# A six-slot split ring for quarters 1 to 3 of the second layer, with the lookahead and step constants moved to match

A Trainium2 kernel in raw Bass, reviewed for correctness before it was run.

## The reference

~~~python
import numpy as np
import jax
import jax.numpy as jnp
def _softmax(x, axis=-1):
    return jax.nn.softmax(x, axis=axis)
def _gelu(x):
    return jax.nn.gelu(x, approximate=True)
def _silu(x):
    return jax.nn.silu(x)
def _sigmoid(x):
    return jax.nn.sigmoid(x)
def _layernorm(x, axis=-1, eps=1e-05):
    m = jnp.mean(x, axis=axis, keepdims=True)
    v = jnp.var(x, axis=axis, keepdims=True)
    return (x - m) / jnp.sqrt(v + eps)
def _scatter_add(tgt, idx, src, axis=0):
    return tgt.at[idx].add(src)
def _segment_sum(src, seg, n):
    return jax.ops.segment_sum(src, seg, n)
kernel_name = 'mk_adj_resnorm_d2_adj_r2_710379'
def setup_inputs(seed: int=0):
    np.random.seed(seed)
    _w = jnp.asarray
    def _rec_inputs():
        import jax
        import jax.numpy as jnp
        _gk = jax.random.key(seed)
        x = -0.0005207 + 1.001 * jax.random.normal(jax.random.fold_in(_gk, 1), (4096, 128), jnp.float32)
        _a = jax.random.bernoulli(jax.random.fold_in(_gk, 2), 0.000488281, (4096, 4096))
        _a = jnp.logical_or(_a, jnp.swapaxes(_a, -1, -2))
        _a = jnp.logical_or(_a, jnp.eye(4096, dtype=bool))
        _af = _a.astype(jnp.float32)
        _af = _af * jax.random.uniform(jax.random.fold_in(_gk, 3), (4096, 4096), jnp.float32, 0.05, 1)
        adj = _af
        return (x, adj)
    x, adj = _rec_inputs()
    def _L0_gnn_setup():
        import jax, jax.numpy as jnp
        import numpy as np
        N = 4096
        D = 128
        L = 3
        def _cxin_conv(x, a, eps, W, b):
            ax = a @ x
            h = ax + (1.0 + eps[0]) * ax
            for i in range(L):
                h = jax.nn.relu(h @ W[i].T + b[i])
            return h
        key = jax.random.key(seed)
        ks = jax.random.split(key, 8)
        s = 1.0 / np.sqrt(D)
        return {'x1': jax.random.normal(ks[0], (N, D), jnp.float32), 'x2': jax.random.normal(ks[1], (N, D), jnp.float32), 'G1': jax.random.uniform(ks[2], (N, N), jnp.float32), 'G2': jax.random.uniform(ks[3], (N, N), jnp.float32), 'eps1': jnp.zeros((1,), jnp.float32), 'eps2': jnp.zeros((1,), jnp.float32), 'W1': jax.random.normal(ks[4], (L, D, D), jnp.float32) * s, 'b1': jnp.zeros((L, D), jnp.float32), 'W2': jax.random.normal(ks[5], (L, D, D), jnp.float32) * s, 'b2': jnp.zeros((L, D), jnp.float32), 'Wm': jax.random.normal(ks[6], (D, 2 * D), jnp.float32) * (1.0 / np.sqrt(2 * D)), 'bm': jnp.zeros((D,), jnp.float32)}
    _L0_gnn_all = _L0_gnn_setup()
    _L0_gnn_in = {k: v for k, v in _L0_gnn_all.items() if k in ('x2', 'eps1', 'eps2', 'W1', 'b1', 'W2', 'b2', 'Wm', 'bm')}
    del _L0_gnn_all
    def _L1_gnn_setup():
        import jax, jax.numpy as jnp
        import numpy as np
        N, F_IN, F_OUT = (4096, 128, 128)
        key = jax.random.key(seed)
        k1, k2, k3, k4 = jax.random.split(key, 4)
        X = jax.random.normal(k1, (N, F_IN), dtype=jnp.float32)
        A = jax.random.uniform(k2, (N, N), dtype=jnp.float32)
        W = jax.random.normal(k3, (F_OUT, F_IN), dtype=jnp.float32) * (1.0 / np.sqrt(F_IN))
        b = jax.random.normal(k4, (F_OUT,), dtype=jnp.float32) * 0.01
        return {'X': X, 'A': A, 'W': W, 'b': b}
    _L1_gnn_all = _L1_gnn_setup()
    _L1_gnn_in = {k: v for k, v in _L1_gnn_all.items() if k in ('W', 'b')}
    del _L1_gnn_all
    return {'x': x, 'adj': adj, 'L0_gnn_x2': _L0_gnn_in['x2'], 'L0_gnn_eps1': _L0_gnn_in['eps1'], 'L0_gnn_eps2': _L0_gnn_in['eps2'], 'L0_gnn_W1': _L0_gnn_in['W1'], 'L0_gnn_b1': _L0_gnn_in['b1'], 'L0_gnn_W2': _L0_gnn_in['W2'], 'L0_gnn_b2': _L0_gnn_in['b2'], 'L0_gnn_Wm': _L0_gnn_in['Wm'], 'L0_gnn_bm': _L0_gnn_in['bm'], 'L1_gnn_W': _L1_gnn_in['W'], 'L1_gnn_b': _L1_gnn_in['b']}
def reference(x, adj, L0_gnn_x2, L0_gnn_eps1, L0_gnn_eps2, L0_gnn_W1, L0_gnn_b1, L0_gnn_W2, L0_gnn_b2, L0_gnn_Wm, L0_gnn_bm, L1_gnn_W, L1_gnn_b):
    import jax
    import jax.numpy as jnp
    def _L0_gnn_ref(x1, x2, G1, G2, eps1, eps2, W1, b1, W2, b2, Wm, bm):
        import jax, jax.numpy as jnp
        import numpy as np
        N = 4096
        D = 128
        L = 3
        def _cxin_conv(x, a, eps, W, b):
            ax = a @ x
            h = ax + (1.0 + eps[0]) * ax
            for i in range(L):
                h = jax.nn.relu(h @ W[i].T + b[i])
            return h
        out1 = _cxin_conv(x1, G1, eps1, W1, b1)
        out2 = _cxin_conv(x2, G2, eps2, W2, b2)
        merged = jnp.concatenate((out1, out2), axis=1)
        return merged @ Wm.T + bm
    def _L1_gnn_ref(X, A, W, b):
        import jax, jax.numpy as jnp
        import numpy as np
        N, F_IN, F_OUT = (4096, 128, 128)
        A_hat = A + jnp.eye(A.shape[0], dtype=A.dtype)
        deg = jnp.sum(A_hat, axis=1)
        d = jnp.where(deg > 0, jax.lax.rsqrt(deg), 0.0)
        A_norm = d[:, None] * A_hat * d[None, :]
        out = A_norm @ X
        out = out @ W.T + b
        return out
    x = _layernorm(x + _L0_gnn_ref(x, L0_gnn_x2, adj, adj, L0_gnn_eps1, L0_gnn_eps2, L0_gnn_W1, L0_gnn_b1, L0_gnn_W2, L0_gnn_b2, L0_gnn_Wm, L0_gnn_bm), axis=-1)
    x = _layernorm(x + _L1_gnn_ref(x, adj, L1_gnn_W, L1_gnn_b), axis=-1)
    return x
_drawn_inputs = setup_inputs
def setup_inputs(seed=0):
    import zlib
    import numpy as np
    out = dict(_drawn_inputs(seed))
    spreads = {'L0_gnn_b1': (0.0, 0.1), 'L0_gnn_b2': (0.0, 0.1), 'L0_gnn_bm': (0.0, 0.1)}
    factors = {'L1_gnn_b': 6.937}
    for name, (base, spread) in spreads.items():
        noise = np.random.default_rng([zlib.crc32(name.encode()), seed]).standard_normal(out[name].shape)
        drawn = base * np.exp(spread * noise) if base else spread * noise
        out[name] = jnp.asarray(drawn.astype(out[name].dtype))
    for name, factor in factors.items():
        out[name] = (out[name] * factor).astype(out[name].dtype)
    return out
~~~

## The kernel before

This version passed the check below.

Parts that the change does not touch are left out, as marked.

~~~python
from contextlib import ExitStack
import concourse.bass as bass
from concourse import mybir
F32 = mybir.dt.float32
F32R = mybir.dt.float32r
ALU = mybir.AluOpType
ACT = mybir.ActivationFunctionType
P = 128
N = 4096
QUARTERS = 4
QW = N // QUARTERS
KB = QW // P
HB = KB // 2
JB = N // P
PAIRS = JB // 2
CW = 512
CH = QW // CW
M = 2 * CH
LAYERS = 3
RAW = 4
RAW2 = 4
SPLIT = 4
LN_EPS = 1e-5
LAST = QUARTERS - 1
QUADS = tuple((0, 1, LAST * 2 + c) + tuple(m for m in range(2, JB // 4) if m != LAST * 2 + c) for c in range(CH))
HALF_UNITS = JB // CH
EXTRA = JB - 2
TW = CW // 2
TAIL = ((0, 4), (4, 6), (6, 8))
TINY = 1.1754944e-38
W1_AT = 0
W2_AT = W1_AT + LAYERS * P
WM_AT = W2_AT + LAYERS * P
WO_AT = WM_AT + 2 * P
BM_AT = WO_AT + P
BO_AT = BM_AT + P
B1_AT = BO_AT + P
B2_AT = B1_AT + LAYERS
EPS_AT = B2_AT + LAYERS
PARAMS = EPS_AT + 2
PE_DENSE = ({3: 0, 5: 1, 8: 2}, {1: 0, 3: 1, 5: 2})
PE_MERGE = (10, 7)
PE_PROJECT = 1
ACT_EVACUATE = 2
ACT_RELU = tuple({k + SPLIT: l for k, l in plan.items()} for plan in PE_DENSE)
DVE_RESIDUAL = tuple(k + SPLIT for k in PE_MERGE)
STATISTICS = (2, 4)
TB = 32
GROUPS = P // TB
DVE_AGGREGATE = tuple(k + 1 + KB // s for k, s in zip(DVE_RESIDUAL, STATISTICS))
DVE_TURN = (5, 4)
DVE_BASE = (10, 7)
DVE_SHIFT = tuple(k + 2 for k in DVE_AGGREGATE)
ACT_NORM = (22, 18)
ACT_COPY_AY = 1
DVE_MAKE_Y = (KB + 4, 2 * KB + 4, 3 * KB + 4, 22)
ACT_ROUND_Y = tuple(k + 1 for k in DVE_MAKE_Y)
DVE_SPLIT_Y = tuple(k + 2 for k in DVE_MAKE_Y)
AHEAD = 3
DVE_RESIDUAL2 = PE_PROJECT + SPLIT
DVE_STATISTICS2 = DVE_RESIDUAL2 + KB
DVE_AGGREGATE2 = DVE_STATISTICS2 + KB // 2
DVE_SHIFT2 = DVE_AGGREGATE2 + 3
ACT_NORM2 = DVE_SHIFT2 + 2
X_PIECES = [(0, 0, 2), (0, 2, 4), (0, 4, KB), (1, 0, KB), (2, 0, KB), (3, 0, KB)]
X_PIECE_AT = {KB * q + k: i for i, (q, k, _) in enumerate(X_PIECES)}
X_AFTER = {1: 1, 3: 2, 7: 3, 12: 4, 20: 5}
def build(nc, a_t, x12, params, out):
    with ExitStack() as ctx:
        def sb(name, shape, dt=F32):
            return ctx.enter_context(nc.sbuf_tensor(name, shape, dt))
        def sem(name):
            return ctx.enter_context(nc.semaphore(name))
        x1hi = sb("x1hi", [P, QUARTERS, QW], F32R)
        x1lo = sb("x1lo", [P, QUARTERS, QW], F32R)
        with ExitStack() as first_use:
            x2s = first_use.enter_context(nc.sbuf_tensor("x2s", [P, QUARTERS, 2, QW], F32R))
            hlo = first_use.enter_context(nc.sbuf_tensor("hlo", [P, M, CW], F32R))
        raw2 = sb("raw2", [P, RAW2, 2, QW])
        yt = sb("yt", [P, KB, P])
        outn = sb("outn", [P, QW])
        with ExitStack() as first_layer:
            rowsum = first_layer.enter_context(nc.sbuf_tensor("rowsum", [P, QW], F32))
            turned = first_layer.enter_context(nc.sbuf_tensor("turned", [P, QW], F32))
        alo_extra = sb("alo_extra", [P, JB - EXTRA, QW], F32R)
        x2hi, x2lo = x2s[:, :, 0, :], x2s[:, :, 1, :]
        xn = sb("xn", [P, QUARTERS, QW])
        raw = sb("raw", [P, RAW, 2, QW])
        ahi = sb("ahi", [P, SPLIT, QW], F32R)
        alo = sb("alo", [P, SPLIT, QW], F32R)
        h = sb("h", [P, M, CW])
        hhi = sb("hhi", [P, M, CW], F32R)
        rowsum_all = sb("rowsum_all", [P, QW])
        partial = sb("partial", [P, QW // TB])
        own = sb("own", [P, QW // TB])
        degree = sb("degree", [P, KB])
        my_group = sb("my_group", [P, QW // TB])
        same_place = sb("same_place", [P, P])
        xb = sb("xb", [P, KB, P])
# ... lines 100 to 115 left out
        ps = [ctx.enter_context(nc.psum_tensor(f"ps{i}", [P, CW], F32)) for i in range(M)]
        pd = ctx.enter_context(nc.psum_tensor("pd", [P, M, CW], F32))
        merged = pd[:, 0:2, :].rearrange("p c (k d) -> p (c k) d", d=P)
        merged_last = lambda k: pd[:, 1 + k // TAIL[2][0], (k % 4) * P:(k % 4 + 1) * P] if k >= HB else merged[:, k, :]
        totals = pd[:, 2, 0:QW // TB]
        params_in = sem("params_in")
        x_in = [sem(f"x_in{i}") for i in range(len(X_PIECES))]
# ... lines 123 to 175 left out
        wlo_ready = sem("wlo_ready")
        as_f32 = lambda ap: ap.bitcast(F32)
        def wait(eng, s, value):
            if not isinstance(value, int) or value > 0:
                eng.wait_ge(s, value)
        x_hi_parts = (x1hi, x2hi)
        x_lo_parts = (x1lo, x2lo)
        block_of = lambda t, j: t[:, j // KB, (j % KB) * P:(j % KB + 1) * P]
        def raw_tile(layer, n):
            p = n // 2
            if layer == 0:
                return raw[:, p % RAW, n % 2, :]
            p %= RAW + RAW2
            return raw[:, p, n % 2, :] if p < RAW else raw2[:, p - RAW, n % 2, :]
        def wait_raw1(eng, q, n):
            s, turn = n // 2 % (RAW + RAW2), n // 2 // (RAW + RAW2)
            per_quarter = 16 * PAIRS // (RAW + RAW2)
            if s < RAW:
                eng.wait_ge(raw_in[s], q * per_quarter + 16 * (QUARTERS * PAIRS // RAW + turn + 1))
            else:
                eng.wait_ge(raw2_in[s - RAW], q * per_quarter + 16 * (turn + 1))
        def unit(n):
            c, i = n // HALF_UNITS, n % HALF_UNITS
            return c, 4 * QUADS[c][i // 2] + 2 * (i % 2)
        def wait_unit(eng, n):
            s, turn = n // 2 % (RAW + RAW2), n // 2 // (RAW + RAW2)
            if n % 2 == 0:
                eng.wait_ge(unit_in[s], 16 * (turn + 1))
            else:
                wait_raw1(eng, LAST, n)
        def squares_of(n):
            c, j = unit(n)
            k = j - LAST * KB - c * KB // CH
            return [t * CW + (k + t) * P for t in range(2)] if 0 <= k < KB // CH else []
        def identities_last(n):
            return LAST * KB + sum(len(squares_of(i)) for i in range(n + 1))
        def ring_hi(n, last):
            if last and n >= EXTRA:
                m = 2 * (n - EXTRA)
                return hhi[:, m:m + 2, :].rearrange("p m w -> p (m w)")
            return ahi[:, n % SPLIT, :]
        def ring_lo(n, last):
            if last and n >= EXTRA:
                return alo_extra[:, n - EXTRA, :]
            return alo[:, n % SPLIT, :]
        def identities(q, n):
            return q * KB + min(max(n - q * KB + 1, 0), KB)
        def bias_rows(at):
            return par[:, at:at + P].rearrange("p (o d) -> p o d", o=1).to_broadcast([P, KB, P])
        def quarter(t, q):
            if isinstance(q, int):
                return t[:, q, :].rearrange("p (k d) -> p k d", d=P)
            return t[:, bass.ds(q, 1), :].rearrange("p o (k d) -> p (o k) d", d=P)
        block = ctx.enter_context(nc.Block())
        @block.sync
        def _(sp):
            def load_x(i):
# ... lines 233 to 241 left out
            for c in range(CH):
                cols = slice(c * CW, (c + 1) * CW)
                sp.dma_start(raw[:, 0, 0, cols], a_t[0][:, 0, cols]).then_inc(half_in[c], 16)
            sp.dma_start(raw[:, 0, 1], a_t[0][:, 1]).then_inc(raw_in[0], 16)
# ... lines 246 to 252 left out
            def load(dst, p):
                src = a_t[p] if isinstance(p, int) else a_t[bass.ds(p, 1)].rearrange("o p t i -> (o p) t i")
                return sp.dma_start(dst, src)
            def load0(g, s):
                sp.wait_ge(raw_used, g * RAW + (s + 1 - RAW))
                load(raw[:, s], g * RAW + s).then_inc(raw_in[s], 16)
            def load2(g):
                sp.wait_ge(block_used, (QUARTERS - 1) * JB + (g + 1) * KB)
                load(raw2[:, g], RAW + g).then_inc(raw2_in[g], 16)
            groups = QUARTERS * PAIRS // RAW
            for g in (1, 2):
                for s in range(RAW):
                    load0(g, s)
                load_x(3 + g)
            with sp.Fori(3, groups - 1) as g:
                for s in range(RAW):
                    load0(g, s)
# ... lines 270 to 280 left out
            turns = groups * RAW // (RAW + RAW2)
            with sp.Fori(1, turns - turns // QUARTERS) as g:
                for s in range(RAW + RAW2):
                    sp.wait_ge(lo_ready, g * (2 * (RAW + RAW2)) + (QUARTERS * JB + 2 * (s + 1 - RAW - RAW2)))
                    dst, landed = (raw[:, s], raw_in[s]) if s < RAW else (raw2[:, s - RAW], raw2_in[s - RAW])
                    load(dst, g * (RAW + RAW2) + s).then_inc(landed, 16)
            for m in range(PAIRS):
                s, c = m % (RAW + RAW2), m // (PAIRS // CH)
                pair = LAST * PAIRS + 2 * QUADS[c][m % (PAIRS // CH)]
                sp.wait_ge(lo_ready, QUARTERS * JB + 2 * (LAST * PAIRS + m + 1 - RAW - RAW2))
                dst, landed = (raw[:, s], raw_in[s]) if s < RAW else (raw2[:, s - RAW], raw2_in[s - RAW])
                for r, done in enumerate((unit_in[s], landed)):
                    sp.dma_start(dst[:, r, :].rearrange("p (t w) -> p t w", w=CW),
                                 a_t[pair + r][:, :, c * CW:(c + 1) * CW]).then_inc(done, 16)
            for g, (k0, k1) in enumerate(TAIL):
                sp.wait_ge(tail_ready[g], 1)
                sp.dma_start(out[LAST][:, k0 * P:k1 * P], outn[:, k0 * P:k1 * P]).then_inc(tail_written, 16)
            sp.wait_ge(tail_written, 16 * len(TAIL))
        @block.tensor
        def _(pe):
            def products(q, layer, n, stationary, first_wait):
                at = q * JB + (layer * QUARTERS * JB + n + 1)
                banks = [(b, c) for b in range(len(stationary)) for c in range(CH)]
                hi = [ahi[:, n % SPLIT, c * CW:(c + 1) * CW] for c in range(CH)]
                lo = [alo[:, n % SPLIT, c * CW:(c + 1) * CW] for c in range(CH)]
                first = isinstance(at, int) and at == 1
                if not first:
                    wait(pe, hi_ready, at)
                    wait(pe, lo_ready, at)
                if n in (0, JB - 1):
                    order = [(b, c, k) for b, c in banks for k in range(3)]
                else:
                    order = [(b, c, k) for b in range(len(stationary)) for k in range(3) for c in range(CH)]
                for b, c, k in order:
                    whi, wlo = stationary[b]
                    w, a = ((whi, hi), (whi, lo), (wlo, hi))[k]
                    bank = b * CH + c
                    if n == 0 and k == 0:
                        first_wait(bank)
                        if first and b == 0:
                            pe.wait_ge(lo_half if c == 0 else lo_ready, 1)
                    mm = pe.matmul(ps[bank][:, :], block_of(w, n), a[c],
                                   start=(n == 0 and k == 0), stop=(n == JB - 1 and k == 2))
                    if n == JB - 1 and k == 2 and (b, c) != banks[-1]:
                        mm.then_inc(ay_done if layer else ax_done, 1)
                mm.then_inc(block_used, 1)
            def dense(q, l, plan):
                for m in range(M):
                    if plan == 0:
                        wait(pe, hlo_ready, q * (LAYERS * M) + (M * l + m + 1))
                        passes = ((whi, hhi), (whi, hlo), (wlo, hhi))
                    else:
                        wait(pe, h_ready, q * (4 * M) + (M * l + m + 1))
                        passes = ((par, h),)
                    at = (W1_AT, W2_AT)[m // CH] + l * P
                    for k, (w, a) in enumerate(passes):
                        mm = pe.matmul(pd[:, m, :], w[:, at:at + P], a[:, m, :], start=(k == 0),
                                       stop=(k == len(passes) - 1))
                    mm.then_inc(dense_done, 1)
            def merge(q):
                wait(pe, h_ready, q * (4 * M) + 4 * M)
                wait(pe, partial_ready, q + 1)
                pe.matmul(totals, same_place[:, :], partial[:, :], start=True, stop=True, skip_group_check=True)
                for k in range(KB):
                    for b in range(2):
                        mm = pe.matmul(merged[:, k, :], h[:, CH * b + k // 4, (k % 4) * P:(k % 4 + 1) * P],
                                       par[:, WM_AT + b * P:WM_AT + (b + 1) * P],
                                       start=(k % 4 == 0 and b == 0), stop=(k % 4 == 3 and b == 1),
                                       skip_group_check=True)
                mm.then_inc(merge_done, 1)
            def mlp_step(q, n, plan):
# ... lines 352 to 359 left out
            def layer0_quarter(q, before):
                def empty(bank):
                    if before is not None:
                        wait(pe, h_ready, before * (4 * M) + (bank + 1))
                for n in range(JB):
                    if before is None and n in X_PIECE_AT:
                        pe.wait_ge(x_split, 2 * (X_PIECE_AT[n] + 1))
                    products(q, 0, n, ((x1hi, x1lo), (x2hi, x2lo)), empty)
                    if before is not None:
                        mlp_step(before, n, 0)
            def project(q, chunks=CH, blocks=range(KB)):
                wait(pe, ay_copied, q * CH + chunks)
                pe.wait_ge(z_ready, q + QUARTERS)
                for k in blocks:
                    to, first = (merged_last(k), blocks[0]) if q is LAST else (merged[:, k, :], k - k % 4)
                    mm = pe.matmul(to, h[:, k // 4, (k % 4) * P:(k % 4 + 1) * P],
                                   par[:, WO_AT:WO_AT + P], start=(k == first),
                                   stop=(k % 4 == 3 or k == blocks[-1]), skip_group_check=True)
                mm.then_inc(project_done, 1)
            def unit_products(n, cols, open_bank, bank, opens, closes):
                c, j = unit(n)
                hi, lo = ring_hi(n, True), ring_lo(n, True)
                for t in range(2):
                    at = slice(t * CW + cols.start, t * CW + cols.stop)
                    for k, (w, a) in enumerate(((x1hi, hi), (x1lo, hi), (x1hi, lo))):
                        if open_bank and t == 0 and k == 2:
                            pe.wait_ge(lo_ready, (QUARTERS + LAST) * JB + n + 1)
                        mm = pe.matmul(bank, block_of(w, j + t), a[:, at], start=(n == opens and t == 0 and k == 0),
                                       stop=(n == closes and t == 1 and k == 2), skip_group_check=True)
                return mm
            def last_quarter():
                for n in range(JB - SPLIT):
                    c = n // HALF_UNITS
                    pe.wait_ge(hi_ready, (QUARTERS + LAST) * JB + n + 1)
                    if n % HALF_UNITS == 0:
                        pe.wait_ge(ay_copied, (LAST - 1) * CH + c + 1)
                    mm = unit_products(n, slice(0, CW), True, ps[c][:, :], c * HALF_UNITS, (c + 1) * HALF_UNITS - 1)
                    mm.then_inc(block_used, 1)
                    if n == PE_PROJECT:
                        project(LAST - 1)
                    if n == HALF_UNITS + PE_PROJECT + 2:
                        project(LAST, 1, range(KB // CH))
                for half in range(2):
                    for n in range(JB - SPLIT, JB):
                        if half == 0:
                            pe.wait_ge(hi_ready, (QUARTERS + LAST) * JB + n + 1)
                        mm = unit_products(n, slice(half * TW, (half + 1) * TW), half == 0, ps[1 + half][:, 0:TW],
                                           (None, JB - SPLIT)[half], JB - 1)
                        if half:
                            mm.then_inc(block_used, 1)
                            if n == JB - SPLIT + 1:
                                project(LAST, 2, range(*TAIL[1]))
                    if half == 0:
                        mm.then_inc(ay_done, 1)
            def layer1_quarter(q, before):
                def empty(bank):
                    if before is None:
                        wait(pe, h_ready, (QUARTERS - 1) * 4 * M + bank + 1)
                    else:
                        wait(pe, ay_copied, before * CH + (bank + 1))
                for n in range(JB):
                    if before is None and n % KB == 0:
                        pe.wait_ge(y_ready, n // KB + 1)
                    products(q, 1, n, ((x1hi, x1lo),), empty)
                    if before is None:
                        mlp_step(QUARTERS - 1, n, 1)
                    elif n == PE_PROJECT:
                        project(before)
            layer0_quarter(0, None)
            pe.wait_ge(const_ready, 2 + GROUPS)
            pe.wait_ge(params_in, 16)
            pe.wait_ge(wlo_ready, 1)
            with pe.Fori(1, QUARTERS) as q:
                layer0_quarter(q, q - 1)
            layer1_quarter(0, None)
            with pe.Fori(1, QUARTERS - 1) as q:
                layer1_quarter(q, q - 1)
            last_quarter()
            pe.wait_ge(ay_added, 1)
            project(LAST, 3, range(*TAIL[2]))
        @block.scalar
        def _(act):
            def round_x(i):
                q, k0, k1 = X_PIECES[i]
                act.wait_ge(x_in[i], 16)
                for b in range(2):
                    act.activation(x_hi_parts[b][:, q, k0 * P:k1 * P], xn[:, 2 * (q % 2) + b, k0 * P:k1 * P],
                                   ACT.Copy).then_inc(x_hi, 1)
            def round_a(q, layer, n):
                p = n // 2
                if layer == 0:
                    start = isinstance(q, int) and q == 0 and p < RAW
                    if start and n == 0:
                        for c in range(CH):
                            act.wait_ge(half_in[c], 16)
                            act.activation(ahi[:, 0, c * CW:(c + 1) * CW], raw[:, 0, 0, c * CW:(c + 1) * CW],
                                           ACT.Copy).then_inc((hi_half, hi_ready)[c], 1)
                        return
                    if start and n % 2 == 0:
                        act.wait_ge(even_in[p], 16)
                    elif n % 2 == 0 or start:
                        act.wait_ge(raw_in[p % RAW], q * (16 * PAIRS // RAW) + 16 * (p // RAW + 1))
                else:
                    if q == LAST:
                        wait_unit(act, n)
                        if squares_of(n):
                            act.wait_ge(identity_added, identities_last(n))
                    else:
                        if n % 2 == 0:
                            wait_raw1(act, q, n)
                        if n // KB == q:
                            act.wait_ge(identity_added, identities(q, n))
                last = layer == 1 and q == LAST
                if not (last and n >= EXTRA):
                    wait(act, block_used, q * JB + (layer * QUARTERS * JB + n + 1 - SPLIT))
                act.activation(ring_hi(n, last), raw_tile(layer, n), ACT.Copy).then_inc(hi_ready, 1)
            def round_h(q, l, m):
                wait(act, h_ready, q * (4 * M) + (M * l + m + 1))
                act.activation(hhi[:, m, :], h[:, m, :], ACT.Copy).then_inc(hhi_ready, 1)
            def evacuate(q):
                for m in range(M):
                    if m < M - 1:
                        wait(act, ax_done, q * (M - 1) + (m + 1))
                    else:
                        wait(act, block_used, q * JB + JB)
                    act.activation(h[:, m, :], ps[m][:, :], ACT.Identity,
                                   scale=gain[:, m // CH:m // CH + 1]).then_inc(h_ready, 1)
            def relu(q, l, plan):
                for m in range(M):
                    wait(act, dense_done, q * (LAYERS * M) + (M * l + m + 1))
                    at = (B1_AT, B2_AT)[m // CH] + l
                    act.activation(h[:, m, :], pd[:, m, :], ACT.Relu,
                                   bias=par[:, at:at + 1]).then_inc(h_ready, 1)
                    if plan == 0 and l < LAYERS - 1:
                        round_h(q, l + 1, m)
            def normalise(done, dst, ready, blocks):
# ... lines 496 to 501 left out
            def mlp_step(q, n, plan):
                if n == ACT_EVACUATE:
                    evacuate(q)
                if plan == 0 and n in (ACT_EVACUATE + 1, ACT_EVACUATE + 2):
                    for m in range(CH):
                        round_h(q, 0, CH * (n - ACT_EVACUATE - 1) + m)
                if n in ACT_RELU[plan]:
                    relu(q, ACT_RELU[plan][n], plan)
                at, size = ACT_NORM[plan], 2
                if at <= n < at + KB // size:
                    if isinstance(q, int):
                        to = lambda k: xn[:, q, k * P:(k + 1) * P]
                    else:
                        to = lambda k: xn[:, bass.ds(q, 1), k * P:(k + 1) * P].rearrange("p o d -> p (o d)")
                    normalise(q + 1, to, xn_ready, range(size * (n - at), size * (n - at + 1)))
            def round_y(g):
                act.wait_ge(yt_ready, g + 1)
                act.wait_ge(block_used, (QUARTERS - 1) * JB + KB * (g + 1))
                act.activation(x1hi[:, g, :], yt[:, :, :].rearrange("p k d -> p (k d)"),
                               ACT.Copy).then_inc(yhi_ready, 1)
            def copy_ay(q):
                for c in range(CH):
                    if c < CH - 1:
                        wait(act, ay_done, q * (CH - 1) + (c + 1))
                    else:
                        wait(act, block_used, q * JB + (QUARTERS * JB + JB))
                    act.activation(h[:, c, :], ps[c][:, :], ACT.Copy).then_inc(ay_copied, 1)
            to_outn = lambda k: outn[:, k * P:(k + 1) * P]
            def finish(q, k):
# ... lines 531 to 536 left out
            def layer0_quarter(q, before):
                for n in range(JB):
                    round_a(q, 0, n)
                    if before is not None:
                        mlp_step(before, n, 0)
                    elif n in X_AFTER:
                        round_x(X_AFTER[n])
                    if q is QUARTERS - 1 and n in ACT_ROUND_Y[:QUARTERS - 1]:
                        round_y(ACT_ROUND_Y.index(n))
            def layer1_quarter(q, before):
                for n in range(JB):
                    round_a(q, 1, n)
                    if before is None:
                        mlp_step(QUARTERS - 1, n, 1)
                        if n == ACT_ROUND_Y[QUARTERS - 1]:
                            round_y(QUARTERS - 1)
                    else:
                        if n == ACT_COPY_AY:
                            copy_ay(before)
                        if ACT_NORM2 <= n < ACT_NORM2 + KB // 2:
                            finish(before, 2 * (n - ACT_NORM2))
                        if n == ACT_NORM2 + KB // 2:
                            store(before)
                        if q == LAST and n == HALF_UNITS + SPLIT - 1:
                            act.wait_ge(block_used, (QUARTERS + LAST) * JB + HALF_UNITS)
                            act.activation(h[:, 0, :], ps[0][:, :], ACT.Copy).then_inc(ay_copied, 1)
            round_x(0)
            layer0_quarter(0, None)
            act.wait_ge(params_in, 16)
            act.wait_ge(gain_ready, 1)
            act.activation(whi[:, :], par[:, 0:WM_AT], ACT.Copy).then_inc(whi_ready, 1)
            with act.Fori(1, QUARTERS - 1) as q:
                layer0_quarter(q, q - 1)
            layer0_quarter(QUARTERS - 1, QUARTERS - 2)
            layer1_quarter(0, None)
            for q in range(1, QUARTERS):
                layer1_quarter(q, q - 1)
            act.wait_ge(ay_done, LAST + 1)
            act.activation(h[:, 1, 0:TW], ps[1][:, 0:TW], ACT.Copy).then_inc(ay_copied, 1)
            act.activation(h[:, 1, TW:CW], ps[1][:, TW:CW], ACT.Copy).then_inc(ay_copied, 1)
            act.wait_ge(out_written, 16 * LAST)
            for g in range(2):
# ... lines 579 to 584 left out
        def _(dve):
            def split_x(i):
                q, k0, k1 = X_PIECES[i]
                for b in range(2):
                    dve.wait_ge(x_hi, 2 * i + b + 1)
                    dve.tensor_tensor(x_lo_parts[b][:, q, k0 * P:k1 * P], xn[:, 2 * (q % 2) + b, k0 * P:k1 * P],
                                      as_f32(x_hi_parts[b][:, q, k0 * P:k1 * P]), ALU.subtract).then_inc(x_split, 1)
            def split_a(q, layer, n):
                if layer == 0 and n == 0 and isinstance(q, int) and q == 0:
                    for c in range(CH):
                        dve.wait_ge((hi_half, hi_ready)[c], 1)
                        dve.tensor_tensor(alo[:, 0, c * CW:(c + 1) * CW], raw[:, 0, 0, c * CW:(c + 1) * CW],
                                          as_f32(ahi[:, 0, c * CW:(c + 1) * CW]),
                                          ALU.subtract).then_inc((lo_half, lo_ready)[c], 1)
                    return
                last = layer == 1 and q == LAST
                wait(dve, hi_ready, q * JB + (layer * QUARTERS * JB + n + 1))
                dve.tensor_tensor(ring_lo(n, last), raw_tile(layer, n),
                                  as_f32(ring_hi(n, last)), ALU.subtract).then_inc(lo_ready, 1)
            def sum_rows(q, n):
                tile = raw_tile(0, n)
                if n == 1:
                    wait(dve, raw_used, q * PAIRS)
                    dve.tensor_tensor(rowsum[:, :], raw[:, 0, 0, :], tile, ALU.add).then_inc(raw_used, 1)
                elif n % 2 == 0 and n:
                    wait(dve, raw_used, q * PAIRS + n // 2)
                    dve.tensor_tensor(rowsum[:, :], rowsum[:, :], tile, ALU.add).then_inc(rowsum_step, 1)
                elif n % 2:
                    wait(dve, rowsum_step, q * (PAIRS - 1) + n // 2)
                    to = rowsum_all if n == JB - 1 else rowsum
                    dve.tensor_tensor(to[:, :], rowsum[:, :], tile, ALU.add).then_inc(raw_used, 1)
            def split_h(q, l, m):
                wait(dve, hhi_ready, q * (LAYERS * M) + (M * l + m + 1))
                dve.tensor_tensor(hlo[:, m, :], h[:, m, :], as_f32(hhi[:, m, :]),
                                  ALU.subtract).then_inc(hlo_ready, 1)
            def residual_base(q):
                dve.tensor_tensor(xb[:, :, :], as_f32(quarter(x1hi, q)), as_f32(quarter(x1lo, q)),
                                  ALU.add).then_inc(xb_step, 1)
            def residual_bias(q):
# ... lines 624 to 655 left out
            def statistics_taken(done):
                wait(dve, stats_step, done)
            def aggregate(blocks=range(KB), last=None):
                for k in blocks:
                    i = dve.bn_aggr(mv[:, k, :], stats[:, k, :])
# ... lines 661 to 707 left out
            def split_y(g):
                dve.wait_ge(yhi_ready, g + 1)
                dve.tensor_tensor(quarter(x1lo, g), yt[:, :, :], as_f32(quarter(x1hi, g)),
                                  ALU.subtract).then_inc(y_ready, 1)
                dve.tensor_tensor(quarter(xn, g), quarter(xn, g), bias_rows(BO_AT), ALU.add).then_inc(base_ready, 1)
            def y_step(n, quarters):
                for g in quarters:
                    if n == DVE_MAKE_Y[g]:
                        make_y(g)
                    if n == DVE_SPLIT_Y[g]:
                        split_y(g)
            def add_identity(q, n):
                wait_raw1(dve, q, n)
                k = n % KB
                square = raw_tile(1, n)[:, k * P:(k + 1) * P]
                dve.tensor_tensor(square, square, identity[:, :], ALU.add).then_inc(identity_added, 1)
            def add_identities_last(n):
                wait_unit(dve, n)
                for at in squares_of(n):
# ... lines 727 to 740 left out
            def finish_step(q, n):
                if 0 <= n - DVE_RESIDUAL2 < KB:
                    k = n - DVE_RESIDUAL2
                    residual2(q, 0, (k,), KB - 1)
                if 0 <= n - DVE_STATISTICS2 < KB // 2:
# ... lines 746 to 754 left out
            def layer0_quarter(q, before):
                for n in range(JB):
                    if before is not None and n == DVE_AGGREGATE[0]:
                        statistics_taken(before * KB + KB)
                    split_a(q, 0, n)
                    sum_rows(q, n)
                    if before is not None:
                        mlp_step(before, n, 0)
                    elif n in X_AFTER:
                        split_x(X_AFTER[n])
                    if q is QUARTERS - 1:
                        y_step(n, range(QUARTERS - 1))
                        if n + AHEAD >= JB:
                            add_identity(0, n + AHEAD - JB)
            def layer1_quarter(q, before):
                for n in range(JB):
                    if before is None and n == DVE_AGGREGATE[1]:
                        statistics_taken(QUARTERS * KB)
                    elif before is not None and n == DVE_AGGREGATE2:
                        statistics_taken((before + QUARTERS + 1) * KB)
                    split_a(q, 1, n)
                    if before is None:
                        mlp_step(QUARTERS - 1, n, 1)
                        y_step(n, (QUARTERS - 1,))
                    else:
                        finish_step(before, n)
                    if q == LAST:
                        if n + AHEAD < JB and squares_of(n + AHEAD):
                            add_identities_last(n + AHEAD)
                    elif (n + AHEAD) // KB == q:
                        add_identity(q, n + AHEAD)
            split_x(0)
            layer0_quarter(0, None)
            dve.wait_ge(const_ready, 2 + GROUPS)
            dve.wait_ge(params_in, 16)
            dve.tensor_scalar(gain[:, :], par[:, EPS_AT:EPS_AT + 2], 1.0, 1.0, ALU.add, ALU.add).then_inc(gain_ready, 1)
            dve.wait_ge(whi_ready, 1)
            dve.tensor_tensor(wlo[:, :], par[:, 0:WM_AT], as_f32(whi[:, :]), ALU.subtract).then_inc(wlo_ready, 1)
            with dve.Fori(1, QUARTERS - 1) as q:
                layer0_quarter(q, q - 1)
            layer0_quarter(QUARTERS - 1, QUARTERS - 2)
            layer1_quarter(0, None)
            for q in range(1, QUARTERS):
                layer1_quarter(q, q - 1)
            for g, (k0, k1) in enumerate(TAIL):
                if g == 2:
                    dve.wait_ge(ay_copied, LAST * CH + 3)
                    dve.wait_ge(block_used, 2 * QUARTERS * JB)
                    dve.tensor_tensor(h[:, 1, TW:CW], ps[2][:, 0:TW], h[:, 1, TW:CW], ALU.add).then_inc(ay_added, 1)
                residual2(LAST, g, range(k0, k1), k1 - 1, k0)
                if g == 2:
# ... lines 806 to 816 left out
            for k in range(*TAIL[2]):
                i = dve.tensor_scalar(outn[:, k * P:(k + 1) * P], z[:, k, :], mv[:, k, 0:1], rstd[:, k:k + 1],
                                      ALU.subtract, ALU.mult)
            i.then_inc(tail_ready[2], 1)
        @block.gpsimd
# ... lines 822 to 852 left out
_OUT = (N, P)
def kernel(**inputs):
# ... lines 855 to 876 left out
    aps = [nc.dram_tensor(k, v.shape, F32, kind="ExternalInput").ap() for k, v in arrays.items()]
    out = nc.dram_tensor("out", (QUARTERS, P, QW), F32, kind="ExternalOutput").ap()
# ... lines 879 to 882 left out
~~~

## The change

In the second layer the buffers `hhi` and `alo_extra` are idle from quarter 1 on, so the ring of rounded and remainder tiles grows from four slots to six for quarters 1, 2 and 3. `slot`, `ring_hi`, `ring_lo` and `used_ahead` replace the special case for the last two units. ScalarE and VectorE can then run further ahead of TensorE across a quarter boundary. The copy of the accumulated banks, the projection, the residual steps and the identity additions move later or further ahead to suit, and TensorE's loop over quarters 1 and 2 is unrolled so that the slots are known at build time.

~~~diff
--- before.py
+++ after.py
@@ -19,13 +19,13 @@
 LAYERS = 3
 RAW = 4
 RAW2 = 4
 SPLIT = 4
+SPLIT2 = SPLIT + 2
 LN_EPS = 1e-5
 LAST = QUARTERS - 1
 QUADS = tuple((0, 1, LAST * 2 + c) + tuple(m for m in range(2, JB // 4) if m != LAST * 2 + c) for c in range(CH))
 HALF_UNITS = JB // CH
-EXTRA = JB - 2
 TW = CW // 2
 TAIL = ((0, 4), (4, 6), (6, 8))
 TINY = 1.1754944e-38
 W1_AT = 0
@@ -39,9 +39,9 @@
 EPS_AT = B2_AT + LAYERS
 PARAMS = EPS_AT + 2
 PE_DENSE = ({3: 0, 5: 1, 8: 2}, {1: 0, 3: 1, 5: 2})
 PE_MERGE = (10, 7)
-PE_PROJECT = 1
+PE_PROJECT = 2
 ACT_EVACUATE = 2
 ACT_RELU = tuple({k + SPLIT: l for k, l in plan.items()} for plan in PE_DENSE)
 DVE_RESIDUAL = tuple(k + SPLIT for k in PE_MERGE)
 STATISTICS = (2, 4)
@@ -51,14 +51,15 @@
 DVE_TURN = (5, 4)
 DVE_BASE = (10, 7)
 DVE_SHIFT = tuple(k + 2 for k in DVE_AGGREGATE)
 ACT_NORM = (22, 18)
-ACT_COPY_AY = 1
+ACT_COPY_AY = 3
 DVE_MAKE_Y = (KB + 4, 2 * KB + 4, 3 * KB + 4, 22)
 ACT_ROUND_Y = tuple(k + 1 for k in DVE_MAKE_Y)
 DVE_SPLIT_Y = tuple(k + 2 for k in DVE_MAKE_Y)
 AHEAD = 3
-DVE_RESIDUAL2 = PE_PROJECT + SPLIT
+AHEAD2 = 5
+DVE_RESIDUAL2 = PE_PROJECT + SPLIT2
 DVE_STATISTICS2 = DVE_RESIDUAL2 + KB
 DVE_AGGREGATE2 = DVE_STATISTICS2 + KB // 2
 DVE_SHIFT2 = DVE_AGGREGATE2 + 3
 ACT_NORM2 = DVE_SHIFT2 + 2
@@ -81,9 +82,9 @@
         outn = sb("outn", [P, QW])
         with ExitStack() as first_layer:
             rowsum = first_layer.enter_context(nc.sbuf_tensor("rowsum", [P, QW], F32))
             turned = first_layer.enter_context(nc.sbuf_tensor("turned", [P, QW], F32))
-        alo_extra = sb("alo_extra", [P, JB - EXTRA, QW], F32R)
+        alo_extra = sb("alo_extra", [P, SPLIT2 - SPLIT, QW], F32R)
         x2hi, x2lo = x2s[:, :, 0, :], x2s[:, :, 1, :]
         xn = sb("xn", [P, QUARTERS, QW])
         raw = sb("raw", [P, RAW, 2, QW])
         ahi = sb("ahi", [P, SPLIT, QW], F32R)
@@ -208,17 +209,30 @@
             k = j - LAST * KB - c * KB // CH
             return [t * CW + (k + t) * P for t in range(2)] if 0 <= k < KB // CH else []
         def identities_last(n):
             return LAST * KB + sum(len(squares_of(i)) for i in range(n + 1))
-        def ring_hi(n, last):
-            if last and n >= EXTRA:
-                m = 2 * (n - EXTRA)
+        def slot(layer, q, n):
+            if layer == 1 and isinstance(q, int) and q > 0:
+                return ((q - 1) * JB + n) % SPLIT2
+            return n % SPLIT
+        def ring_hi(layer, q, n):
+            i = slot(layer, q, n)
+            if i >= SPLIT:
+                m = 2 * (i - SPLIT)
                 return hhi[:, m:m + 2, :].rearrange("p m w -> p (m w)")
-            return ahi[:, n % SPLIT, :]
-        def ring_lo(n, last):
-            if last and n >= EXTRA:
-                return alo_extra[:, n - EXTRA, :]
-            return alo[:, n % SPLIT, :]
+            return ahi[:, i, :]
+        def ring_lo(layer, q, n):
+            i = slot(layer, q, n)
+            return alo_extra[:, i - SPLIT, :] if i >= SPLIT else alo[:, i, :]
+        def used_ahead(layer, q, n):
+            at = q * JB + (layer * QUARTERS * JB + n + 1)
+            if layer == 1 and isinstance(q, int) and q > 0:
+                i = (q - 1) * JB + n
+                if i >= SPLIT2:
+                    return at - SPLIT2
+                if i >= SPLIT:
+                    return 0
+            return at - SPLIT
         def identities(q, n):
             return q * KB + min(max(n - q * KB + 1, 0), KB)
         def bias_rows(at):
             return par[:, at:at + P].rearrange("p (o d) -> p o d", o=1).to_broadcast([P, KB, P])
@@ -300,10 +314,10 @@
         def _(pe):
             def products(q, layer, n, stationary, first_wait):
                 at = q * JB + (layer * QUARTERS * JB + n + 1)
                 banks = [(b, c) for b in range(len(stationary)) for c in range(CH)]
-                hi = [ahi[:, n % SPLIT, c * CW:(c + 1) * CW] for c in range(CH)]
-                lo = [alo[:, n % SPLIT, c * CW:(c + 1) * CW] for c in range(CH)]
+                hi = [ring_hi(layer, q, n)[:, c * CW:(c + 1) * CW] for c in range(CH)]
+                lo = [ring_lo(layer, q, n)[:, c * CW:(c + 1) * CW] for c in range(CH)]
                 first = isinstance(at, int) and at == 1
                 if not first:
                     wait(pe, hi_ready, at)
                     wait(pe, lo_ready, at)
@@ -377,9 +391,9 @@
                                    stop=(k % 4 == 3 or k == blocks[-1]), skip_group_check=True)
                 mm.then_inc(project_done, 1)
             def unit_products(n, cols, open_bank, bank, opens, closes):
                 c, j = unit(n)
-                hi, lo = ring_hi(n, True), ring_lo(n, True)
+                hi, lo = ring_hi(1, LAST, n), ring_lo(1, LAST, n)
                 for t in range(2):
                     at = slice(t * CW + cols.start, t * CW + cols.stop)
                     for k, (w, a) in enumerate(((x1hi, hi), (x1lo, hi), (x1hi, lo))):
                         if open_bank and t == 0 and k == 2:
@@ -396,9 +410,9 @@
                     mm = unit_products(n, slice(0, CW), True, ps[c][:, :], c * HALF_UNITS, (c + 1) * HALF_UNITS - 1)
                     mm.then_inc(block_used, 1)
                     if n == PE_PROJECT:
                         project(LAST - 1)
-                    if n == HALF_UNITS + PE_PROJECT + 2:
+                    if n == HALF_UNITS + PE_PROJECT + 1:
                         project(LAST, 1, range(KB // CH))
                 for half in range(2):
                     for n in range(JB - SPLIT, JB):
                         if half == 0:
@@ -431,9 +445,9 @@
             pe.wait_ge(wlo_ready, 1)
             with pe.Fori(1, QUARTERS) as q:
                 layer0_quarter(q, q - 1)
             layer1_quarter(0, None)
-            with pe.Fori(1, QUARTERS - 1) as q:
+            for q in range(1, QUARTERS - 1):
                 layer1_quarter(q, q - 1)
             last_quarter()
             pe.wait_ge(ay_added, 1)
             project(LAST, 3, range(*TAIL[2]))
@@ -468,12 +482,10 @@
                         if n % 2 == 0:
                             wait_raw1(act, q, n)
                         if n // KB == q:
                             act.wait_ge(identity_added, identities(q, n))
-                last = layer == 1 and q == LAST
-                if not (last and n >= EXTRA):
-                    wait(act, block_used, q * JB + (layer * QUARTERS * JB + n + 1 - SPLIT))
-                act.activation(ring_hi(n, last), raw_tile(layer, n), ACT.Copy).then_inc(hi_ready, 1)
+                wait(act, block_used, used_ahead(layer, q, n))
+                act.activation(ring_hi(layer, q, n), raw_tile(layer, n), ACT.Copy).then_inc(hi_ready, 1)
             def round_h(q, l, m):
                 wait(act, h_ready, q * (4 * M) + (M * l + m + 1))
                 act.activation(hhi[:, m, :], h[:, m, :], ACT.Copy).then_inc(hhi_ready, 1)
             def evacuate(q):
@@ -556,9 +568,9 @@
                         if ACT_NORM2 <= n < ACT_NORM2 + KB // 2:
                             finish(before, 2 * (n - ACT_NORM2))
                         if n == ACT_NORM2 + KB // 2:
                             store(before)
-                        if q == LAST and n == HALF_UNITS + SPLIT - 1:
+                        if q == LAST and n == HALF_UNITS + SPLIT2 - 1:
                             act.wait_ge(block_used, (QUARTERS + LAST) * JB + HALF_UNITS)
                             act.activation(h[:, 0, :], ps[0][:, :], ACT.Copy).then_inc(ay_copied, 1)
             round_x(0)
             layer0_quarter(0, None)
@@ -596,12 +608,11 @@
                         dve.tensor_tensor(alo[:, 0, c * CW:(c + 1) * CW], raw[:, 0, 0, c * CW:(c + 1) * CW],
                                           as_f32(ahi[:, 0, c * CW:(c + 1) * CW]),
                                           ALU.subtract).then_inc((lo_half, lo_ready)[c], 1)
                     return
-                last = layer == 1 and q == LAST
                 wait(dve, hi_ready, q * JB + (layer * QUARTERS * JB + n + 1))
-                dve.tensor_tensor(ring_lo(n, last), raw_tile(layer, n),
-                                  as_f32(ring_hi(n, last)), ALU.subtract).then_inc(lo_ready, 1)
+                dve.tensor_tensor(ring_lo(layer, q, n), raw_tile(layer, n),
+                                  as_f32(ring_hi(layer, q, n)), ALU.subtract).then_inc(lo_ready, 1)
             def sum_rows(q, n):
                 tile = raw_tile(0, n)
                 if n == 1:
                     wait(dve, raw_used, q * PAIRS)
@@ -778,12 +789,15 @@
                         y_step(n, (QUARTERS - 1,))
                     else:
                         finish_step(before, n)
                     if q == LAST:
-                        if n + AHEAD < JB and squares_of(n + AHEAD):
-                            add_identities_last(n + AHEAD)
-                    elif (n + AHEAD) // KB == q:
-                        add_identity(q, n + AHEAD)
+                        if n + AHEAD2 < JB and squares_of(n + AHEAD2):
+                            add_identities_last(n + AHEAD2)
+                    elif q == 0:
+                        if n + AHEAD < KB:
+                            add_identity(q, n + AHEAD)
+                    elif (n + AHEAD2) // KB == q:
+                        add_identity(q, n + AHEAD2)
             split_x(0)
             layer0_quarter(0, None)
             dve.wait_ge(const_ready, 2 + GROUPS)
             dve.wait_ge(params_in, 16)
~~~

## The check

The check is the build for the chip, then a run in the instruction-level simulator with its race detector on. The run must end, and the outputs must be finite and agree with the reference within bounds. The ways it can end:

A. it passes
B. a data race: two accesses to the same memory (SBUF, PSUM or DRAM) that nothing orders, a PSUM bank conflict among them
C. a semaphore race: a wait that different increments can meet, or an increment or clear that is not ordered with a wait and can change what the wait sees
D. deadlock or hang: instructions wait on each other for ever, whether the build finds the cycle, the simulator stops, or the run times out
E. NaN or inf turns up in an output or on the way
F. wrong values: finite, but they differ from the reference by more than the check allows
G. a read of memory that was never written or still holds another tile's data, or an access out of bounds
H. the build refuses the kernel: no space, an operand or instruction that the hardware rules do not allow, or a check of the builder such as low-precision accumulation
I. the chip stops the program with an error

## The review, before the run

**Ring reuse, quarter 0 to 1.** Quarter 0 of layer 1 ends with tiles 28 to 31 in slots 0 to 3. In quarter 1, `used_ahead` gives `at - SPLIT` for n = 0 to 3, so n = 3 waits for `block_used` ≥ 160, which is all of quarter 0. For n = 4 and 5 it returns 0 and the wait is skipped, but ScalarE has already passed 160. Safe.

**Ring reuse, later.** From i = 6 on the wait is `at - SPLIT2`, exactly the previous holder of the slot. VectorE writes `ring_lo` only after `hi_ready` for the same tile, so it inherits that order. Units 28 to 31 of the last quarter are read twice and occupy slots 2, 3, 4 and 5; nothing overwrites them. Safe.

**Aliases.** `hhi` was last read by the dense passes of quarter 2's MLP, in `layer0_quarter(3)`; plan 1 uses `(par, h)`. TensorE passed those before `block_used` reached 160. `alo_extra` lies over `rowsum` and `turned`. Quarter 3's use of `turned` precedes `partial_ready`, which `merge` waits for inside layer 1 quarter 0, so the same chain covers it.

**Shapes.** Two `CW` rows of `hhi` make one `QW` tile. Under `Fori`, `q` is not an int, but that occurs only with layer 0, where `slot` returns `n % SPLIT`. Safe.

**Accumulator copy and projection.** ScalarE copies at n = 3. Rounding tiles 0 to 3 needs at most the previous quarter complete, so TensorE's wait on `ay_copied` at n = 0 can be met. `project(before)` follows block 2. VectorE's first `residual2` is at n = 8, and tile 8 needs only block 2 done. In the last quarter, `project(LAST, 1, ...)` after unit 19 needs ScalarE's copy after tile 21, and tile 21 needs only units 0 to 15. No cycle. The finishing steps end at n = 29, inside the quarter.

**Identity additions, quarters 0 to 2.** Quarter 0 receives tiles 0 to 2 from `layer0_quarter(3)` and tiles 3 to 7 from `n + AHEAD < KB`. Quarter 1 runs at n = 3 to 10 and quarter 2 at n = 11 to 18. That is 8 each, so `identity_added` = 24 on entry to the last quarter.

**Identity additions, last quarter: the least trusted place.** `QUADS[c]` has `LAST * 2 + c` at position 2, so `unit(n)` reaches the diagonal at i = 4 and 5. `squares_of` is therefore non-empty for n = 4, 5, 20 and 21, two squares each.

VectorE calls `add_identities_last(n + AHEAD2)` for n from 0, so the smallest unit it can serve is 5. Unit 4 would need n = -1. With the old `AHEAD` of 3, units 4 and 5 were served at n = 1 and 2. No visible line serves unit 4 from quarter 2.

The counts follow:
- VectorE at n = 0 serves unit 5, and `identity_added` becomes 26.
- ScalarE at n = 4 waits for `identities_last(4)` = 24 + 2 = 26. Unit 5's increments satisfy it, so unit 4 is rounded without its identity.
- ScalarE at n = 5 waits for `identities_last(5)` = 28.
- VectorE's next additions come at n = 15 and 16, for units 20 and 21. To get there it must pass `split_a` at n = 5, which waits for `hi_ready` ≥ 7·32 + 6 = 230.
- ScalarE is held before it makes increment 230, and `hi_ready` stays at 229.

ScalarE waits for VectorE and VectorE waits for ScalarE. TensorE stops at unit 5 on the same `hi_ready` value, and the output DMAs for the tail never start. This is the unsatisfiable set of semaphore waits that the Trainium skill's "Debugging Trainium Hangs" names as a usual cause of a hang.

The missing identity would also give wrong values, but the run cannot reach the output. The early pass at 26 is not a race: all the increments come from VectorE in order, and ScalarE reads unit 4's tile while VectorE has written unit 5's.

Numerics and PSUM banks are otherwise unchanged.

Chances: A 2%, B 2%, C 1%, D 92%, E 0%, F 2%, G 0%, H 1%, I 0%.

Forecast: D

## The result

The version deadlocked.

~~~text
DeadlockException: Deadlock detected!
simulate(): machine quiescent with 48 timeline(s) still parked — deadlock:
  core 0 I-2291: parked on DeviceAcquire { device: Engine { engine: PE, component: WAIT_STAGE }, role: OTHER, parts: DeviceParts { mask: 65535, mode: 0 } }
  core 0 I-2291: parked on SemWait { wait: SyncWait { sync_type: semaphore, id: 130, ant_name: Some("hi_ready"), wait_mode: sem_ge_imm, wait_value: Some(230), wait_reg: None }, receive_overhead_ns: 29 }
  core 0 I-2292: parked on DeviceAcquire { device: Engine { engine: PE, component: WAIT_STAGE }, role: OTHER, parts: DeviceParts { mask: 65535, mode: 0 } }
  core 0 I-2294: parked on DeviceAcquire { device: Engine { engine: PE, component: WAIT_STAGE }, role: OTHER, parts: DeviceParts { mask: 65535, mode: 0 } }
  core 0 I-2295: parked on DeviceAcquire { device: Engine { engine: PE, component: WAIT_STAGE }, role: OTHER, parts: DeviceParts { mask: 65535, mode: 0 } }
  core 0 I-2296: parked on DeviceAcquire { device: Engine { engine: PE, component: WAIT_STAGE }, role: OTHER, parts: DeviceParts { mask: 65535, mode: 0 } }
  core 0 I-2297: parked on DeviceAcquire { device: Engine { engine: PE, component: WAIT_STAGE }, role: OTHER, parts: DeviceParts { mask: 65535, mode: 0 } }
  core 0 I-2299: parked on DeviceAcquire { device: Engine { engine: PE, component: WAIT_STAGE }, role: OTHER, parts: DeviceParts { mask: 65535, mode: 0 } }
  core 0 I-2300: parked on DeviceAcquire { device: Engine { engine: PE, component: WAIT_STAGE }, role: OTHER, parts: DeviceParts { mask: 65535, mode: 0 } }
  core 0 I-2313: parked on Devic
~~~

## The repair

A later version passed the same check. Against the failing version:

~~~diff
--- before.py
+++ after.py
@@ -784,20 +784,21 @@
                     elif before is not None and n == DVE_AGGREGATE2:
                         statistics_taken((before + QUARTERS + 1) * KB)
                     split_a(q, 1, n)
                     if before is None:
                         mlp_step(QUARTERS - 1, n, 1)
                         y_step(n, (QUARTERS - 1,))
                     else:
                         finish_step(before, n)
                     if q == LAST:
-                        if n + AHEAD2 < JB and squares_of(n + AHEAD2):
-                            add_identities_last(n + AHEAD2)
+                        for i in range(0 if n == 0 else n + AHEAD2, min(n + AHEAD2 + 1, JB)):
+                            if squares_of(i):
+                                add_identities_last(i)
                     elif q == 0:
                         if n + AHEAD < KB:
                             add_identity(q, n + AHEAD)
                     elif (n + AHEAD2) // KB == q:
                         add_identity(q, n + AHEAD2)
             split_x(0)
             layer0_quarter(0, None)
             dve.wait_ge(const_ready, 2 + GROUPS)
             dve.wait_ge(params_in, 16)
~~~

## Why

**The fault.** The lookahead for identity additions in the last quarter grew from `AHEAD = 3` to `AHEAD2 = 5`, but the loop that uses it still starts at n = 0. VectorE runs `if n + AHEAD2 < JB and squares_of(n + AHEAD2):`, so the lowest unit it can reach is 5.

The units that need an identity follow from `QUADS`. Entry 2 of `QUADS[c]` is `LAST * 2 + c`, so `unit(n)` reaches the diagonal at positions 4 and 5 of each half. `squares_of` is non-empty, with two squares, for n = 4, 5, 20 and 21. With `AHEAD`, units 4 and 5 were served at n = 1 and 2. With `AHEAD2`, unit 4 would need n = -1, and no other branch serves it.

**The counts.**
- Quarters 0 to 2 give 8 additions each, so `identity_added` is 24 on entry.
- VectorE at n = 0 adds unit 5's two squares, which makes 26.
- ScalarE at n = 4 waits for `identities_last(4)` = 26. That passes on unit 5's increments, and unit 4 is rounded without its identity.
- ScalarE at n = 5 waits for `identities_last(5)` = 28, before the activation that would raise `hi_ready` to 230.

**The cycle, in code order.** VectorE's trips n = 1 to 4 add nothing, since units 6 to 9 hold no squares. At n = 5 its `split_a` waits for `hi_ready` ≥ 7·32 + 5 + 1 = 230. Its next identity additions lie behind that wait, at n = 15 and 16 for units 20 and 21.

ScalarE's activation for unit 5 lies behind its own wait for 28. So ScalarE waits for additions that VectorE has not reached, and VectorE waits for the increment that ScalarE has not reached.

TensorE is a bystander. In `last_quarter` at n = 5 it waits for `(QUARTERS + LAST) * JB + n + 1` = 230. The tool prints this entry: PE parked on `hi_ready` with `wait_value: Some(230)`. `products` never asks for more than 224, so the value identifies the trip. The other PE entries are parked on that engine's wait stage.

**The repair.** `for i in range(0 if n == 0 else n + AHEAD2, min(n + AHEAD2 + 1, JB)):` makes the first trip cover units 0 to 5. Units 4 and 5 are both served at n = 0, which brings the count to 28. Every later trip covers unit n + 5 alone, as before, and the `min` replaces the old bound test.

This is a cure. It supplies the missing additions and leaves the wait values as they were. Because unit 4 is served before unit 5, the value 26 again means that unit 4 is done. Lowering the wait at unit 5 alone would have left unit 4 without its identity and moved the hang to unit 21, whose wait for 32 exceeds the total of 30 additions (not run).

The repair leaves the six-slot ring, `used_ahead`, `PE_PROJECT`, `ACT_COPY_AY`, the unrolled TensorE loop and the branches for quarters 0 to 2 unchanged. The version with them passed, so they are not the cause.

**Not settled.** The tool's list is cut off before it names ScalarE or VectorE, so their two waits come from counting code. The body of `add_identities_last` is partly left out; one increment per square is taken from `identities_last`. A lookahead of 4 would also reach unit 4 from n = 0 (not run).

## On a chip

By the code, a chip would hang as well: each wait precedes, in its engine's own order, the increment that the other engine needs, whatever the timing. The Trainium skill's page "Debugging Trainium Hangs" lists unsatisfiable semaphore waits as a cause of kernel hangs. No run on a chip is shown.

## The review in hindsight

The forecast was right, with the right cause. The deciding step was listing the units for which `squares_of` is non-empty (4, 5, 20, 21) and setting them against the trips that can serve them: "Unit 4 would need n = -1."

Counting `identity_added` up to the last quarter then showed which wait fails. The review did not assume that the first wait after the omission would block: unit 4's wait for 26 passes on unit 5's increments, and the wait for 28 holds.

It named 230 as the `hi_ready` value on which both VectorE and TensorE stop. The tool's message shows that value for TensorE. The closure of the ring, alias and projection questions agrees with the later version, which passed with all of those lines unchanged.

One safe verdict rested on lines left out: that `turned` is finished with before `partial_ready`. The passing run contradicts nothing there.

## What to carry to other kernels

When a lookahead distance grows in a loop of the form "at trip n, prepare item n + d", list the items that need preparing and check that each one below d is served by an earlier loop or a prologue. Here quarter 0 had its first tiles served by the preceding loop, while the last quarter had no such prologue. With a counting semaphore, the omission need not block at the skipped item, because a later item's increments can satisfy its wait. Compare the total of increments with every wait value, and check that the missing work is done as well as that the count is reached.
